# A change to a kernel

A Trainium2 kernel in Tile. Each change is traced through the code before it is run; then its result is given, and at the end why.

## The inputs

From the reference program:

~~~python
kernel_name = 'mk_gnn_resnorm_d4_gnn_r8_95ef42'
~~~

The reference program's inputs, by name, type and shape:

~~~text
x: float32 [12500, 128]
src: int32 [200000]
dst: int32 [200000]
edge_weight: float32 [200000]
L1_gnn_W_conv: float32 [128, 128]
L1_gnn_b_conv: float32 [128]
L1_gnn_gate_W: float32 [128, 64]
L1_gnn_gate_b: float32 [64]
L1_gnn_W1: float32 [64, 128, 256]
L1_gnn_b1: float32 [64, 256]
L1_gnn_W2: float32 [64, 256, 128]
L1_gnn_b2: float32 [64, 128]
L1_gnn_bn_gamma: float32 [128]
L1_gnn_bn_beta: float32 [128]
L3_gnn_W1: float32 [128, 128]
L3_gnn_b1: float32 [128]
L3_gnn_W2: float32 [128, 128]
L3_gnn_b2: float32 [128]
L3_gnn_Wres: float32 [128, 128]
L3_gnn_bres: float32 [128]
~~~

## The kernel

This version passes the check below. Parts that the changes do not touch are left out, as marked.

~~~python
from contextlib import ExitStack
import numpy as np
import concourse.bass as bass
import concourse.tile as tile
from concourse import mybir
from concourse._compat import with_exitstack
# ... lines 7 to 12 stand in the diff
AX = mybir.AxisListType
PSUM = bass.MemoryType.PSUM
DRAM = bass.MemoryType.DRAM
P = 128
N = 12500
D = 128
NT = 98
NP = NT * P
LAST = N - (NT - 1) * P
E = 200000
EC = 1564
EP = P * EC
NBLK = EP // P
NK = 13
NCH = NK * P
PAD = NP
W0 = D + 2
NE = 64
TOPK = 2
HID = 256
CAP = 2 * -(-N * TOPK // NE)
TT = 112
NTT = 7
SL = TT * NTT
DUMP = NE * SL
# ... lines 38 to 43 stand in the diff
    V, S, G, T, Y = nc.vector, nc.scalar, nc.gpsimd, nc.tensor, nc.sync
    const = ctx.enter_context(tc.tile_pool(name="const", bufs=1))
    dram = ctx.enter_context(tc.tile_pool(name="dram", bufs=1, space=DRAM))
    jp = const.tile([P, P], I32, name="jp")
    G.iota(jp, pattern=[[1, P]], base=0, channel_multiplier=-1)
    iota_i = const.tile([P, P], I32, name="iota_i")
    G.iota(iota_i, pattern=[[1, P]], base=0, channel_multiplier=0)
    iota = const.tile([P, P], F32, name="iota")
    V.tensor_copy(iota, iota_i)
    iota_b = const.tile([P, P], BF16, name="iota_b")
    V.tensor_copy(iota_b, iota_i)
    ident = const.tile([P, P], F32, name="ident")
    V.tensor_scalar(ident, jp, 0.0, None, op0=OP.is_equal)
    below = const.tile([P, P], F32, name="below")
    V.tensor_scalar(below, jp, 0.0, None, op0=OP.is_gt)
    below_b = const.tile([P, P], BF16, name="below_b")
    V.tensor_copy(below_b, below)
    ones = const.tile([P, P], F32, name="ones")
    V.memset(ones, 1.0)
    ones_b = const.tile([P, P], BF16, name="ones_b")
    V.memset(ones_b, 1.0)
    def column(name):
        t = const.tile([P, 1], F32, name="c_" + name)
        Y.dma_start(t, a[name].rearrange("(p o) -> p o", o=1))
        return t
    def row(name, n=D):
        t = const.tile([P, n], F32, name="r_" + name)
        Y.dma_start(t, a[name].partition_broadcast(P))
        return t
    def matrix(name, n=D):
        t = const.tile([P, n], F32, name="m_" + name)
        Y.dma_start(t, a[name])
        return t
# ... lines 77 to 82 stand in the diff
    odeg = const.tile([P, NT], F32, name="odeg")
    inv = const.tile([P, NT], F32, name="inv")
# ... lines 85 to 93 stand in the diff
        shape = list(v.shape)
        s = pool.tile(shape, F32, name=tag + "_s")
        r = pool.tile(shape, F32, name=tag + "_r")
        S.activation(s, v, AF.Sqrt)
        V.reciprocal(r, s)
        V.tensor_mul(r, r, v)
# ... lines 100 to 102 left out
    def newton_rsqrt(pool, v, tag):
        shape = list(v.shape)
        s = pool.tile(shape, F32, name=tag + "_s")
        r = pool.tile(shape, F32, name=tag + "_r")
        S.activation(s, v, AF.Sqrt)
# ... lines 108 to 110 left out
        V.tensor_scalar(s, s, -0.5, 1.5, op0=OP.mult, op1=OP.add)
        V.tensor_mul(r, r, s)
        return r
    def bc(v, n):
        return v[:, :, None].to_broadcast([P, v.shape[1], n])
    def layernorm(pool, z, o):
        g = z.shape[1]
        m = pool.tile([P, g], F32, name="ln_m")
        V.tensor_reduce(m, z, AX.X, OP.add)
        V.tensor_scalar_mul(m, m, -1.0 / D)
        zc = pool.tile([P, g, D], F32, name="ln_zc")
        V.tensor_tensor(zc, z, bc(m, D), OP.add)
        sq = pool.tile([P, g, D], F32, name="ln_sq")
        S.activation(sq, zc, AF.Square)
        v = pool.tile([P, g], F32, name="ln_v")
        V.tensor_reduce(v, sq, AX.X, OP.add)
        V.tensor_scalar(v, v, 1.0 / D, LN_EPS, op0=OP.mult, op1=OP.add)
        r = newton_rsqrt(pool, v, "ln")
        V.tensor_tensor(o, zc, bc(r, D), OP.mult)
    def node_rows(table, t0, t1):
        return table[t0 * P:t1 * P, :].rearrange("(t p) f -> p t f", p=P)
# ... lines 132 to 182 stand in the diff
        with tc.tile_pool(name=f"rank{i}", bufs=1) as rk, tc.tile_pool(name=f"rps{i}", bufs=1, space=PSUM) as rps:
            h = rk.tile([P, NB1], F32, name="h")
            V.tensor_sub(h[:, 0:NT], hv[:, 1:NT + 1], hv[:, 0:NT])
            V.tensor_scalar(h[:, NT:NB1], hv[:, NT:NB1], -1.0, float(EC), op0=OP.mult, op1=OP.add)
            b_ps = rps.tile([P, NB1], F32, name="b_ps")
            T.matmul(b_ps, below, h, start=True, stop=True)
            carry = rk.tile([P, NB1], F32, name="carry")
            V.tensor_tensor(carry, cum[:, 0:NB1], b_ps, OP.add)
            keep = rk.tile([P, NB1, KB], BF16, name="keep")
            V.memset(keep, 1.0)
            V.memset(keep[:, :, 0:1], 0.0)
            oh = rk.tile([P, NB1, KB], F32, name="oh")
            oh0 = rk.tile([P, NB1], F32, name="oh0")
            inc = rk.tile([P, NB1, KB], F32, name="inc")
            pos = rk.tile([P, KB], F32, name="pos")
            rows = packed[i].rearrange("r (j k) -> (r j) k", k=3)
            for c in range(0, EC, KB):
                V.tensor_tensor(oh, hi[:, None, c:c + KB].to_broadcast([P, NB1, KB]),
                                bc(iota[:, 0:NB1], KB), OP.is_equal)
                V.tensor_copy(oh0, oh[:, :, 0])
                V.tensor_add(oh[:, :, 0], oh[:, :, 0], carry)
                V.tensor_tensor_scan(inc.rearrange("p b k -> p (b k)"), keep.rearrange("p b k -> p (b k)"),
                                     oh.rearrange("p b k -> p (b k)"), 0.0, OP.mult, OP.add)
                V.tensor_copy(carry, inc[:, :, KB - 1])
                V.tensor_copy(oh[:, :, 0], oh0)
                V.tensor_mul(oh, oh, inc)
                V.tensor_reduce(pos, oh.rearrange("p b k -> p k b"), AX.X, OP.add)
                V.tensor_scalar_add(pos_i[:, c:c + KB], pos, -1.0)
                for k in range(c, c + KB):
                    st = G.indirect_dma_start(
                        out=rows, out_offset=bass.IndirectOffsetOnAxis(ap=pos_i[:, k:k + 1], axis=0),
                        in_=pack[:, k, :], in_offset=None)
# ... lines 215 to 229 stand in the diff
            V.tensor_scalar_min(row[:, k * P:(k + 1) * P], tp[:, 1 - key, :], float(NP - 1))
# ... lines 231 to 242 stand in the diff
        dst_i = pa.tile([P, EC], I32, name="dst_i")
        w_f = pa.tile([P, EC], F32, name="w_f", tag="spare")
        Y.dma_start(src_i, a["src"][0:EP].rearrange("(p c) -> p c", c=EC))
        S.dma_start(dst_i, a["dst"][0:EP].rearrange("(p c) -> p c", c=EC))
        Y.dma_start(w_f, a["edge_weight"].rearrange("(p c) -> p c", c=EC))
        V.memset(X[:, NT - 1, :], 0.0)
        for g in range(0, NT, GM):
            g1 = min(g + GM, NT - 1)
            Y.dma_start(X[:, g:g1, :], node_rows(a["x"], g, g1))
        Y.dma_start(X[:LAST, NT - 1, :], a["x"][(NT - 1) * P:N, :])
        pack = pa.tile([P, EC, 3], F32, name="pack")
        V.tensor_copy(pack[:, :, 0], src_i)
        V.tensor_copy(pack[:, :, 1], dst_i)
        S.copy(pack[:, :, 2], w_f)
        V.tensor_scalar(src_i, src_i, 7, None, op0=OP.logical_shift_right)
        s_hi = pa.tile([P, EC], BF16, name="s_hi")
        V.tensor_copy(s_hi, src_i)
        nxt_i = pa.tile([P, EC], I32, name="nxt_i", tag="spare")
        V.tensor_scalar(nxt_i, dst_i, P - 1, None, op0=OP.bitwise_and)
        V.tensor_copy(d_lo, nxt_i)
# ... lines 263 to 270 stand in the diff
                Y.dma_start(nxt_i, a["dst"][1:EP + 1].rearrange("(p c) -> p c", c=EC))
                V.tensor_scalar(nxt_i, nxt_i, 7, None, op0=OP.logical_shift_right)
                V.tensor_tensor(nxt_i, dst_i, nxt_i, OP.is_gt)
                V.tensor_reduce(hv[:, NT + 1:NT + 2], nxt_i, AX.X, OP.add)
# ... lines 275 to 285 stand in the diff
            S.activation(sq, X[:, g:g + GM, :], AF.Square)
            V.tensor_reduce(ss[:, g:g + GM], sq, AX.X, OP.add)
        sm = pa.tile([P, NT], F32, name="sm")
        V.tensor_scalar_max(sm, ss, EPS * EPS)
        un = newton_sqrt(pa, sm, "un")
        th = pa.tile([P, NT], F32, name="th")
        S.activation(th, un, AF.Tanh)
# ... lines 293 to 296 left out
        V.tensor_scalar(ss, ss, -1.0, 1.0, op0=OP.mult, op1=OP.add)
        V.tensor_scalar_max(ss, ss, EPS)
        V.reciprocal(ss, ss)
        V.tensor_scalar_mul(ss, ss, 2.0)
        V.tensor_mul(th, th, ss)
        V.tensor_scalar_add(ss, ss, -1.0)
        for g in range(0, NT, GM):
            tb = wk.tile([P, GM, D + 1], F32, name="tb")
# ... lines 305 to 359 stand in the diff
                    hi = hp.tile([P, 4, NT], BF16, name="hi")
                    V.tensor_tensor(hi, bc(d_hi[:, c0:c0 + 4], NT),
# ... lines 362 to 373 stand in the diff
        p = pool.tile([P, NT], F32, name="at_p")
        V.tensor_scalar_mul(p, u, 1.0 / 13.0)
        for k in (11, 9, 7, 5, 3):
            V.scalar_tensor_tensor(p, p, 1.0 / k, u, op0=OP.add, op1=OP.mult)
        V.scalar_tensor_tensor(p, p, 1.0, z, op0=OP.add, op1=OP.mult)
        q = pool.tile([P, NT], F32, name="at_q")
        V.tensor_scalar(q, z, -1.0, 1.0, op0=OP.mult, op1=OP.add)
        V.reciprocal(q, q)
        V.scalar_tensor_tensor(q, z, 1.0, q, op0=OP.add, op1=OP.mult)
        r = pool.tile([P, NT], F32, name=tag)
        S.activation(r, q, AF.Ln)
        V.tensor_scalar_mul(r, r, 0.5)
        V.tensor_sub(p, p, r)
        V.tensor_scalar(q, z, 0.25, None, op0=OP.is_lt)
# ... lines 388 to 392 left out
    with tc.tile_pool(name="f0", bufs=1) as pf, tc.tile_pool(name="f0w", bufs=2) as wk:
# ... lines 394 to 396 left out
        sg = pf.tile([P, NT], F32, name="sg")
        V.tensor_scalar(sg, den, 0.0, None, op0=OP.is_ge)
# ... lines 399 to 407 left out
            sq = wk.tile([P, GM, D], F32, name="sq0")
# ... lines 409 to 415 left out
        at = artanh(pf, z, "at1")
        sc = pf.tile([P, NT], F32, name="sc")
        S.activation(sc, at, AF.Tanh, scale=0.5)
# ... lines 419 to 425 left out
        at = artanh(pf, z, "at2")
        V.reciprocal(vn, vn)
        V.tensor_mul(at, at, vn)
        V.tensor_mul(sc, sc, at)
        dm = pf.tile([P, NT], F32, name="dm")
        V.tensor_scalar_max(dm, deg, 1.0)
        V.tensor_copy(inv, newton_rsqrt(pf, dm, "dm"))
        for g in range(0, NT, GM):
            zz = wk.tile([P, GM, D], F32, name="zz")
# ... lines 435 to 447 stand in the diff
    gate_b = row("L1_gnn_gate_b", NE)
    bn_g = row("L1_gnn_bn_gamma")
    bn_b = row("L1_gnn_bn_beta")
    m_w1 = matrix("L3_gnn_W1")
    m_w2 = matrix("L3_gnn_W2")
    m_wr = matrix("L3_gnn_Wres")
# ... lines 454 to 460 stand in the diff
        run = pm.tile([P, NE], F32, name="run")
        V.memset(run, 0.0)
        dump = pm.tile([P, NT, TOPK], F32, name="dump")
        dump_i = pm.tile([P, NT, TOPK], I32, name="dump_i")
        G.iota(dump_i.rearrange("p t k -> p (t k)"), pattern=[[P, NT * TOPK]], base=DUMP, channel_multiplier=1)
        V.tensor_copy(dump, dump_i)
        with tc.tile_pool(name="rt", bufs=2) as wk, tc.tile_pool(name="rtb", bufs=2, space=PSUM) as pb, \
                tc.tile_pool(name="rts", bufs=2, space=PSUM) as psm:
            iota_e = iota[:, None, 0:NE].to_broadcast([P, GM, NE])
            for t0 in range(0, NT, GM):
                acc = A3[:, t0:t0 + GM, 0:D]
                V.tensor_tensor(acc, acc, bc(inv[:, t0:t0 + GM], D), OP.mult)
                pt = pb.tile([P, 8, P], F32, name="pt")
                for i in range(GM):
                    T.transpose(pt[:, i, :], A3[:, t0 + i, 0:D], ident)
                aT = wk.tile([P, GM, P], F32, name="aT")
                S.copy(aT, pt[:, 0:GM, :])
                pn = pb.tile([P, 8, P], F32, name="pt")
                T.matmul(pn[:, 0:4, :], w_conv, aT[:, 0:4, :], start=True, stop=True)
                T.matmul(pn[:, 4:GM, :], w_conv, aT[:, 4:GM, :], start=True, stop=True)
# ... lines 481 to 493 left out
                hot = wk.tile([P, TOPK, GM, NE], F32, name="hot")
# ... lines 495 to 546 left out
        with tc.tile_pool(name="ex", bufs=3) as wk, tc.tile_pool(name="exb", bufs=2, space=PSUM) as pb, \
                tc.tile_pool(name="exh", bufs=2, space=PSUM) as ph_, tc.tile_pool(name="exc", bufs=1) as pc:
# ... lines 549 to 588 left out
        with tc.tile_pool(name="cm", bufs=12) as wk:
            for t in range(NT):
                for k in range(TOPK):
                    yk = wk.tile([P, D], F32, name="yk")
                    G.indirect_dma_start(out=yk, out_offset=None, in_=ybuf[:, :],
                                         in_offset=bass.IndirectOffsetOnAxis(ap=come[:, t, k:k + 1], axis=0))
                    o = A3[:, t, 0:D]
                    V.scalar_tensor_tensor(o, yk, gates[:, t, k:k + 1], o, op0=OP.mult, op1=OP.add)
    with tc.tile_pool(name="bn", bufs=1) as pf, tc.tile_pool(name="bnw", bufs=2) as wk, \
            tc.tile_pool(name="bnp", bufs=1, space=PSUM) as pp:
        def node_mean(get, name):
            ps = pp.tile([P, 4, D], F32, name=name + "_ps")
# ... lines 601 to 609 left out
        for g in range(0, NT, GM):
            zc = A3[:, g:g + GM, 0:D]
            V.tensor_tensor(zc, zc, mean[:, None, :].to_broadcast([P, GM, D]), OP.subtract)
        def squares(t, n, r):
            sq = wk.tile([P, 4, D], F32, name="bsq")
            S.activation(sq[:r, 0:n, :], A3[:r, t:t + n, 0:D], AF.Square)
# ... lines 616 to 620 left out
        inn = const.tile([P, NT], F32, name="inn")
        outn = const.tile([P, NT], F32, name="outn")
        for o, dg in ((inn, deg), (outn, odeg)):
            d1 = pf.tile([P, NT], F32, name="d1")
            V.tensor_scalar(d1, dg, 1.0, 1.0, op0=OP.add, op1=OP.max)
            V.tensor_copy(o, newton_rsqrt(pf, d1, "d1"))
        for g in range(0, NT, GM):
            zz = wk.tile([P, GM, D], F32, name="zz")
            V.tensor_tensor(zz, A3[:, g:g + GM, 0:D], mul[:, None, :].to_broadcast([P, GM, D]), OP.mult)
            V.tensor_tensor(zz, zz, bn_b[:, None, :].to_broadcast([P, GM, D]), OP.add)
            V.tensor_add(zz, zz, X[:, g:g + GM, :])
# ... lines 632 to 639 stand in the diff
            zz = wk.tile([P, GM, D], F32, name="zz")
            V.tensor_tensor(zz, xg, bc(inn[:, g:g + GM], D), OP.mult)
            V.tensor_tensor(zz, zz, A3[:, g:g + GM, 0:D], OP.add)
# ... lines 643 to 650 stand in the diff
        V.tensor_add(bias, r_b2, r_br)
        for t0 in range(0, NT, GM):
            xg = X[:, t0:t0 + GM, :]
            hg = A3[:, t0:t0 + GM, 0:D]
            V.tensor_tensor(hg, hg, xg, OP.add)
            both = []
            for name, get in (("h", lambda t: A3[:, t, 0:D]), ("x", lambda t: X[:, t, :])):
                pt = pp.tile([P, 8, P], F32, name="pt")
                for i in range(GM):
                    T.transpose(pt[:, i, :], get(t0 + i), ident)
                tT = wk.tile([P, GM, P], F32, name=name + "T")
                S.copy(tT, pt[:, 0:GM, :])
                both.append(tT)
            hT, xT = both
            pu = pp.tile([P, 8, P], F32, name="pt")
            T.matmul(pu[:, 0:4, :], m_w1, hT[:, 0:4, :], start=True, stop=True)
            T.matmul(pu[:, 4:GM, :], m_w1, hT[:, 4:GM, :], start=True, stop=True)
            uT = wk.tile([P, GM, P], F32, name="uT")
            S.activation(uT, pu[:, 0:GM, :], AF.Relu, bias=c_b1)
# ... lines 670 to 703 left out
~~~

## The check

Each version is built for the chip and then run in the instruction-level simulator with its race detector on. The run must end, and the outputs must be finite and agree with the reference within bounds. A version can fail by a data race, a semaphore race, a deadlock, NaN or inf, wrong values, a read of memory that it has not written, or a refusal by the build. The simulator fills memory that was never written with NaN and refuses most reads of bytes that still belong to an earlier tile. Tile gives a tile its slot at its first write; tiles of one tag take their slots in the order in which the code first writes them, while other ready work may be reordered; a deadlock over slots is found when the kernel is built.

## Change 1, to the kernel above

~~~diff
--- before.py
+++ after.py
@@ -7,6 +7,8 @@
 from concourse.bass import ds
 F32 = mybir.dt.float32
 BF16 = mybir.dt.bfloat16
+FP16 = mybir.dt.float16
+I16 = mybir.dt.int16
 I32 = mybir.dt.int32
 AF = mybir.ActivationFunctionType
 OP = mybir.AluOpType
@@ -38,6 +40,40 @@
 EPS = 1e-15
 LN_EPS = 1e-5
 GM = 7
+RB = 18
+NBLK0 = NT * RB + 2
+HT = 24
+HC = HT * P
+HB = 9
+NS = 7
+NKL = 7
+NL = NKL * P
+WC = 16
+NW = NL // WC
+WT = 4
+BANK = 512
+MAXC = 256
+def windows(nodes):
+    m = 200000.0 * nodes / N
+    out = []
+    for j in range(HB):
+        lo = hi = None
+        for q in range(int(4 * m) + 1):
+            x, y = q / 4.0, N * (q / 4.0 / m) ** 2
+            if x + 5.0 * x ** 0.5 <= P * j:
+                lo = y
+            if hi is None and x - 5.0 * x ** 0.5 >= P * (j + 1):
+                hi = y
+        lo = 0 if j == 0 else min(HC, int(lo // 64 * 64))
+        hi = HC if hi is None else min(HC, int(-(-hi // 64) * 64))
+        if lo == 0 and hi > BANK // 2:
+            hi = max(hi, BANK)
+        if hi - lo > 2048:
+            lo, hi = (lo + hi) // 2 // 64 * 64 - 1024, (lo + hi) // 2 // 64 * 64 + 1024
+        out.append((lo, hi))
+    return out
+WIN = windows(P)
+WIN_LAST = windows(LAST)
 @with_exitstack
 def gnn_kernel(ctx: ExitStack, tc: tile.TileContext, a, out: bass.AP):
     nc = tc.nc
@@ -77,6 +113,9 @@
     e_row = const.tile([P, NCH], I32, name="e_row")
     e_loc = const.tile([P, NCH], F32, name="e_loc")
     e_off = const.tile([1, NCH], I32, name="e_off")
+    l_slot = e_off[:, 0:NL]
+    l_base = e_off[:, NL:NL + NW]
+    fast_i = const.tile([P, 1], I32, name="fast_i")
     d_lo = const.tile([P, EC], BF16, name="d_lo")
     d_hi = const.tile([P, EC], BF16, name="d_hi")
     deg = const.tile([P, NT], F32, name="deg")
@@ -85,9 +124,12 @@
     xpool = ctx.enter_context(tc.tile_pool(name="x", bufs=1))
     X = xpool.tile([P, NT, D], F32, name="X")
     table0 = dram.tile([NP, D + 1], F32, name="table0")
-    tables = [dram.tile([NP, D], F32, name=f"table{i}") for i in (1, 2, 3)]
-    packed = [dram.tile([NBLK, 3 * P], F32, name=f"packed{i}") for i in (0, 1)]
+    tables = [dram.tile([NP, 3 * D], BF16, name=f"table{i}") for i in (1, 2, 3)]
+    packed = [dram.tile([n, 3 * P], F32, name=f"packed{i}") for i, n in ((0, NBLK0), (1, NBLK))]
     off_d = [dram.tile([NK, P], I32, name=f"off_d{i}") for i in (0, 1)]
+    slot_d = dram.tile([NKL, P], I32, name="slot_d")
+    base_d = dram.tile([NKL, P // WC], I32, name="base_d")
+    counts = dram.tile([NT, P, HC], BF16, name="counts")
     buf = dram.tile([DUMP + NT * TOPK * P, D], F32, name="buf")
     ybuf = dram.tile([DUMP, D], F32, name="ybuf")
     def newton_sqrt(pool, v, tag):
@@ -132,51 +174,78 @@
     def count_below(hi, hv, seen):
         for b in range(1, NT + 1):
             V.tensor_scalar(seen, hi, float(b), None, op0=OP.is_lt, op1=OP.add, accum_out=hv[:, b:b + 1])
-    def chunks(pool, pps, cum, i, off):
-        cum_i = pool.tile([P, NT + 2], I32, name=f"cum_i{i}")
-        V.tensor_copy(cum_i, cum)
-        first_i = pool.tile([P, NT], I32, name="first_i")
-        V.tensor_scalar(first_i, cum_i[:, 0:NT], 7, None, op0=OP.logical_shift_right)
-        last_i = pool.tile([P, NT], I32, name="last_i")
-        V.tensor_scalar_add(last_i, cum_i[:, 1:NT + 1], float(P - 1))
-        V.tensor_scalar(last_i, last_i, 7, None, op0=OP.logical_shift_right)
-        nb = pool.tile([P, NT], F32, name="nb")
-        V.tensor_tensor(nb, last_i, first_i, OP.subtract)
-        some = pool.tile([P, NT], F32, name="some")
-        V.tensor_tensor(some, cum[:, 1:NT + 1], cum[:, 0:NT], OP.is_gt)
+    def chunks(pool, pps, start, count, nblk, nk, keep=None):
+        s_i = pool.tile([P, NT], I32, name="ck_s")
+        V.tensor_copy(s_i, start)
+        first_i = pool.tile([P, NT], I32, name="ck_first")
+        V.tensor_scalar(first_i, s_i, 7, None, op0=OP.logical_shift_right)
+        last = pool.tile([P, NT], F32, name="ck_last")
+        V.tensor_tensor(last, start, count, OP.add)
+        V.tensor_scalar_add(last, last, float(P - 1))
+        V.tensor_copy(s_i, last)
+        V.tensor_scalar(s_i, s_i, 7, None, op0=OP.logical_shift_right)
+        nb = pool.tile([P, NT], F32, name="ck_nb")
+        V.tensor_tensor(nb, s_i, first_i, OP.subtract)
+        some = pool.tile([P, NT], F32, name="ck_some")
+        V.tensor_scalar(some, count, 0.0, None, op0=OP.is_gt)
         V.tensor_mul(nb, nb, some)
-        end = pool.tile([P, NT], F32, name="end")
+        if keep is not None:
+            V.tensor_mul(nb, nb, keep)
+        end = pool.tile([P, NT], F32, name="ck_end")
         V.tensor_tensor_scan(end, ones[:, 0:NT], nb, 0.0, OP.mult, OP.add)
-        shift = pool.tile([P, NT], F32, name="shift")
+        shift = pool.tile([P, NT], F32, name="ck_shift")
         V.tensor_sub(shift, nb, end)
         V.tensor_tensor(shift, shift, first_i, OP.add)
-        ci_i = pool.tile([P, NK], I32, name="ci_i")
+        ci_i = pool.tile([P, NK], I32, name="ck_ci_i")
         G.iota(ci_i, pattern=[[P, NK]], base=0, channel_multiplier=1)
-        ci = pool.tile([P, NK], F32, name="ci")
+        ci = pool.tile([P, NK], F32, name="ck_ci")
         V.tensor_copy(ci, ci_i)
-        cmpt = pool.tile([P, NK, NT], F32, name="cmpt")
-        V.tensor_tensor(cmpt, end[:, None, :].to_broadcast([P, NK, NT]), bc(ci, NT), OP.is_le)
-        tl = pool.tile([P, NK], F32, name=f"tl{i}")
-        V.tensor_reduce(tl, cmpt, AX.X, OP.add)
-        V.tensor_scalar_min(tl, tl, float(NT - 1))
-        V.tensor_tensor(cmpt, iota[:, None, 0:NT].to_broadcast([P, NK, NT]), bc(tl, NT), OP.is_equal)
-        V.tensor_tensor(cmpt, cmpt, shift[:, None, :].to_broadcast([P, NK, NT]), OP.mult)
-        blk = pool.tile([P, NK], F32, name="blk")
-        V.tensor_reduce(blk, cmpt, AX.X, OP.add)
-        V.tensor_add(blk, blk, ci)
-        V.tensor_scalar_min(blk, blk, float(NBLK - 1))
-        blk_i = pool.tile([P, NK], I32, name=f"blk_i{i}")
-        V.tensor_copy(blk_i, blk)
+        cmpt = pool.tile([P, NK, NT], F32, name="ck_cmpt")
+        V.tensor_tensor(cmpt[:, 0:nk], end[:, None, :].to_broadcast([P, nk, NT]), bc(ci[:, 0:nk], NT), OP.is_le)
+        tl = pool.tile([P, NK], F32, name="ck_tl")
+        V.tensor_reduce(tl[:, 0:nk], cmpt[:, 0:nk], AX.X, OP.add)
+        V.tensor_scalar_min(tl[:, 0:nk], tl[:, 0:nk], float(NT - 1))
+        V.tensor_tensor(cmpt[:, 0:nk], iota[:, None, 0:NT].to_broadcast([P, nk, NT]), bc(tl[:, 0:nk], NT),
+                        OP.is_equal)
+        V.tensor_tensor(cmpt[:, 0:nk], cmpt[:, 0:nk], shift[:, None, :].to_broadcast([P, nk, NT]), OP.mult)
+        blk = pool.tile([P, NK], F32, name="ck_blk")
+        V.tensor_reduce(blk[:, 0:nk], cmpt[:, 0:nk], AX.X, OP.add)
+        V.tensor_add(blk[:, 0:nk], blk[:, 0:nk], ci[:, 0:nk])
+        V.tensor_scalar_min(blk[:, 0:nk], blk[:, 0:nk], float(nblk - 1))
+        blk_i = pool.tile([P, NK], I32, name="ck_blk_i")
+        V.tensor_copy(blk_i[:, 0:nk], blk[:, 0:nk])
+        return tl, blk_i, end
+    def offsets(pool, pps, tl, width, i, off):
         to = pool.tile([P, NK], F32, name="to")
-        V.tensor_scalar_mul(to, tl, float(W0))
-        V.tensor_scalar_mul(tl, tl, float(P))
+        V.tensor_scalar_mul(to, tl, float(width))
         to_ps = pps.tile([NK, P], F32, name="to_ps")
         T.transpose(to_ps, to, ident)
         to_i = pool.tile([NK, P], I32, name="to_i")
         V.tensor_copy(to_i, to_ps)
         Y.dma_start(off_d[i], to_i)
         Y.dma_start(off, off_d[i].rearrange("k p -> (k p)").rearrange("(o c) -> o c", o=1))
-        return cum_i, tl, blk_i
+    def window_slots(pool, pps, tl, bad):
+        t_ps = pps.tile([NKL, P], F32, name="t_ps")
+        T.transpose(t_ps, tl[:, 0:NKL], ident)
+        t = pool.tile([NKL, P // WC, WC], F32, name="ws_t")
+        V.tensor_copy(t.rearrange("k w c -> k (w c)"), t_ps)
+        base = pool.tile([NKL, P // WC], F32, name="ws_base")
+        V.tensor_reduce(base, t, AX.X, OP.min)
+        V.tensor_scalar_min(base, base, float(NT - WT))
+        V.tensor_tensor(t, t, base[:, :, None].to_broadcast([NKL, P // WC, WC]), OP.subtract)
+        over = pool.tile([NKL, P], F32, name="ws_over")
+        V.tensor_scalar(over, t.rearrange("k w c -> k (w c)"), float(WT - 1), None, op0=OP.is_gt)
+        V.tensor_reduce(bad[0:NKL], over, AX.X, OP.add)
+        V.tensor_scalar(t, t, float(WT - 1), float(P), op0=OP.min, op1=OP.mult)
+        V.tensor_scalar_mul(base, base, float(P))
+        t_i = pool.tile([NKL, P], I32, name="ws_t_i")
+        V.tensor_copy(t_i, t.rearrange("k w c -> k (w c)"))
+        b_i = pool.tile([NKL, P // WC], I32, name="ws_b_i")
+        V.tensor_copy(b_i, base)
+        Y.dma_start(slot_d, t_i)
+        Y.dma_start(l_slot, slot_d.rearrange("k p -> (k p)").rearrange("(o c) -> o c", o=1))
+        Y.dma_start(base_d, b_i)
+        Y.dma_start(l_base, base_d.rearrange("k p -> (k p)").rearrange("(o c) -> o c", o=1))
     def rank_and_store(hi, hv, cum, pack, pos_i, i):
         KB = 17
         NB1 = NT + 1
@@ -215,15 +284,17 @@
                     if k:
                         tc.declare_no_dep(st.ins, group=f"rank{i}", reason="each edge has a row of its own")
                     tc.add_to_no_dep_group(f"rank{i}", st.ins)
-    def take_chunks(wk, pps, tl, blk_i, i, row, loc, wgt):
+    def take_chunks(pool, wk, pps, tl, blk_i, i, nk, row, loc, wgt):
         key = i
-        for k in range(NK):
+        n0 = pool.tile([P, NK], F32, name="tc_n0")
+        V.tensor_scalar_mul(n0[:, 0:nk], tl[:, 0:nk], float(P))
+        for k in range(nk):
             gt = wk.tile([P, 3 * P], F32, name="gt")
             G.indirect_dma_start(out=gt, out_offset=None, in_=packed[i][:, :],
                                  in_offset=bass.IndirectOffsetOnAxis(ap=blk_i[:, k:k + 1], axis=0))
             g3 = wk.tile([P, 3, P], F32, name="g3")
             V.tensor_copy(g3, gt.rearrange("p (j k) -> p k j", k=3))
-            V.tensor_scalar(g3[:, key, :], g3[:, key, :], tl[:, k:k + 1], None, op0=OP.subtract)
+            V.tensor_scalar(g3[:, key, :], g3[:, key, :], n0[:, k:k + 1], None, op0=OP.subtract)
             tp = pps.tile([P, 3, P], F32, name="tp", bufs=2)
             for j in range(3 if wgt is not None else 2):
                 T.transpose(tp[:, j, :], g3[:, j, :], ident)
@@ -231,12 +302,84 @@
             S.copy(loc[:, k * P:(k + 1) * P], tp[:, key, :])
             if wgt is not None:
                 S.copy(wgt[:, k * P:(k + 1) * P], tp[:, 2, :])
+    def count_edges(bad, cum):
+        with tc.tile_pool(name="ce", bufs=1) as pc, tc.tile_pool(name="cew", bufs=2) as wk, \
+                tc.tile_pool(name="ced", bufs=8) as dp, \
+                tc.tile_pool(name="cet", bufs=1, space=PSUM) as tp_, \
+                tc.tile_pool(name="ceb", bufs=5, space=PSUM) as bp:
+            hs = pc.tile([P, NT, HB], F32, name="hs")
+            hd = pc.tile([P, NT, HB], F32, name="hd")
+            for k in range(NT // NS):
+                gt = wk.tile([NS * RB, 3 * P], F32, name="ce_gt")
+                Y.dma_start(gt, packed[0][k * NS * RB:(k + 1) * NS * RB, :])
+                g2 = wk.tile([NS * RB, 2, P], F32, name="ce_g2")
+                V.tensor_copy(g2, gt.rearrange("p (j k) -> p k j", k=3)[:, 0:2, :])
+                tp = tp_.tile([P, 2, P], F32, name="ce_tp")
+                for j in range(2):
+                    T.transpose(tp[:, j, 0:NS * RB], g2[:, j, :], ident[:NS * RB, :NS * RB])
+                for j, o in ((0, hs), (1, hd)):
+                    S.copy(o[:, k * NS:(k + 1) * NS, :],
+                           tp[:, j, 0:NS * RB].rearrange("p (s b) -> p s b", b=RB)[:, :, 0:HB])
+            first_i = pc.tile([P, NT, HB], I32, name="ce_first_i")
+            G.iota(first_i, pattern=[[P, NT], [0, HB]], base=0, channel_multiplier=0)
+            first = pc.tile([P, NT, HB], F32, name="ce_first")
+            V.tensor_copy(first, first_i)
+            V.tensor_sub(hs, hs, first)
+            for j in range(HB):
+                for t, (lo, hi) in ((slice(0, NT - 1), WIN[j]), (slice(NT - 1, NT), WIN_LAST[j])):
+                    d, m = hd[:, t, j:j + 1], first[:, t, j:j + 1]
+                    V.tensor_scalar(m, d, float(lo), None, op0=OP.is_ge)
+                    V.scalar_tensor_tensor(m, d, float(hi), m, op0=OP.is_lt, op1=OP.mult)
+                    V.tensor_scalar_add(d, d, float(-lo))
+            found = pc.tile([P, 1], F32, name="found")
+            V.tensor_reduce(found, first.rearrange("p t b -> p (t b)"), AX.X, OP.add)
+            f_ps = tp_.tile([P, 1], F32, name="f_ps")
+            T.matmul(f_ps, ones, found, start=True, stop=True)
+            V.tensor_tensor(bad[:, 0:1], f_ps, cum[:, HT:HT + 1], OP.not_equal)
+            iota_h = pc.tile([P, 2048], FP16, name="iota_h")
+            ih_i = pc.tile([P, 2048], I16, name="ih_i")
+            G.iota(ih_i, pattern=[[1, 2048]], base=0, channel_multiplier=0)
+            V.tensor_copy(iota_h, ih_i)
+            out_ps = tp_.tile([P, NT], F32, name="out_ps")
+            for s in range(NT):
+                win = WIN_LAST if s == NT - 1 else WIN
+                used = [j for j in range(HB) if win[j][1] > win[j][0]]
+                at = wk.tile([P, HC], BF16, name="ce_at")
+                sel, to = {}, {}
+                for j in used:
+                    w = win[j][1] - win[j][0]
+                    sel[j] = dp.tile([P, P], BF16, name="ce_s", bufs=18)
+                    V.tensor_scalar(sel[j], iota_b, hs[:, s, j:j + 1], None, op0=OP.is_equal)
+                    to[j] = dp.tile([P, 2048], BF16, name="ce_d")
+                    V.tensor_scalar(to[j][:, 0:w], iota_h[:, 0:w], hd[:, s, j:j + 1], None, op0=OP.is_equal)
+                for j in range(HB):
+                    if j in used:
+                        T.matmul(out_ps[:, s:s + 1], sel[j], ones_b[:, 0:1], start=(j == used[0]), stop=(j == used[-1]))
+                for n in range(HC // BANK):
+                    c0, c1 = n * BANK, (n + 1) * BANK
+                    js = [j for j in used if win[j][0] < c1 and win[j][1] > c0]
+                    whole = [j for j in js if win[j][0] <= c0 and win[j][1] >= c1]
+                    js.remove(whole[0])
+                    js = [whole[0]] + js
+                    ps = bp.tile([P, BANK], F32, name="ce_ps")
+                    for j in js:
+                        a, b = max(win[j][0], c0), min(win[j][1], c1)
+                        T.matmul(ps[:, a - c0:b - c0], sel[j], to[j][:, a - win[j][0]:b - win[j][0]],
+                                 start=(j == js[0]), stop=(j == js[-1]))
+                    S.copy(at[:, c0:c1], ps)
+                Y.dma_start(counts[s], at)
+            many = pc.tile([P, NT], F32, name="many")
+            V.tensor_scalar(many, out_ps, float(MAXC), None, op0=OP.is_gt)
+            V.tensor_reduce(bad[:, 1:2], many, AX.X, OP.add)
     layer0 = ctx.enter_context(ExitStack())
     ep0 = layer0.enter_context(tc.tile_pool(name="edges0", bufs=1))
     s_row = ep0.tile([P, NCH], I32, name="s_row")
     s_loc = ep0.tile([P, NCH], F32, name="s_loc")
     s_w = ep0.tile([P, NCH], F32, name="s_w")
     s_off = ep0.tile([1, NCH], I32, name="s_off")
+    fits = ep0.tile([P, 1], F32, name="fits")
+    bad = ep0.tile([P, 8], F32, name="bad")
+    V.memset(bad, 0.0)
     with tc.tile_pool(name="ea", bufs=1) as pa, tc.tile_pool(name="eps", bufs=1, space=PSUM) as pps, \
             tc.tile_pool(name="l0p", bufs=2) as wk:
         src_i = pa.tile([P, EC], I32, name="src_i")
@@ -263,8 +406,13 @@
         V.tensor_scalar(dst_i, dst_i, 7, None, op0=OP.logical_shift_right)
         V.tensor_copy(d_hi, dst_i)
         seen = pa.tile([P, EC], BF16, name="seen")
-        info = []
-        for i, hi, off in ((0, s_hi, s_off), (1, d_hi, e_off)):
+        blank = pa.tile([P, P, 3], F32, name="blank")
+        V.memset(blank, float(PAD))
+        V.memset(blank[:, :, 2:3], 0.0)
+        for r in range(0, NBLK0, P):
+            n = min(P, NBLK0 - r)
+            Y.dma_start(packed[0][r:r + n, :], blank[:n].rearrange("p r k -> p (r k)"))
+        for i, hi in ((0, s_hi), (1, d_hi)):
             hv = pa.tile([P, NT + 2], F32, name=f"hv{i}")
             V.memset(hv, 0.0)
             if i == 1:
@@ -275,11 +423,22 @@
             count_below(hi, hv, seen)
             cum_ps = pps.tile([P, NT + 2], F32, name="cum_ps")
             T.matmul(cum_ps, ones, hv, start=True, stop=True)
-            cum = pa.tile([P, NT + 2], F32, name=f"cum{i}")
+            cum = ep0.tile([P, NT + 2], F32, name=f"cum{i}")
             V.tensor_copy(cum, cum_ps)
+            count = ep0.tile([P, NT], F32, name=f"count{i}")
+            V.tensor_sub(count, cum[:, 1:NT + 1], cum[:, 0:NT])
             if i == 0:
-                rank_and_store(hi, hv, cum, pack, src_i, 0)
-            info.append((hv, cum) + chunks(pa, pps, cum, i, off))
+                most = pa.tile([P, 1], F32, name="most")
+                V.tensor_reduce(most, count, AX.X, OP.max)
+                V.tensor_scalar(fits, most, float(RB * P), None, op0=OP.is_le)
+                own = pa.tile([P, NT + 1], F32, name="own")
+                V.tensor_scalar_mul(own, iota[:, 0:NT + 1], float(RB * P))
+                V.tensor_sub(own, own, cum[:, 0:NT + 1])
+                V.scalar_tensor_tensor(own, own, fits, cum[:, 0:NT + 1], op0=OP.mult, op1=OP.add)
+                rank_and_store(hi, hv, own, pack, src_i, 0)
+                tl, blk_i, _ = chunks(pa, pps, own[:, 0:NT], count, NBLK0, NK)
+                offsets(pa, pps, tl, W0, 0, s_off)
+                take_chunks(pa, wk, pps, tl, blk_i, 0, NK, s_row, s_loc, s_w)
         ss = pa.tile([P, NT], F32, name="ss")
         for g in range(0, NT, GM):
             sq = wk.tile([P, GM, D], F32, name="sq")
@@ -305,55 +464,72 @@
             V.tensor_tensor(tb[:, :, 0:D], X[:, g:g + GM, :], bc(th[:, g:g + GM], D), OP.mult)
             V.tensor_copy(tb[:, :, D:D + 1], ss[:, g:g + GM, None])
             Y.dma_start(node_rows(table0, g, g + GM), tb)
-        hv, cum, cum_i, _, _ = info[1]
-        ungrouped = nc.values_load(cum_i[0:1, NT + 1:NT + 2], min_val=0, max_val=EP)
+        ung_i = pa.tile([P, 1], I32, name="ung_i")
+        V.tensor_copy(ung_i, cum[:, NT + 1:NT + 2])
+        ungrouped = nc.values_load(ung_i[0:1, 0:1], min_val=0, max_val=EP)
         with tc.If(ungrouped > 0) as branch:
             rank_and_store(d_hi, hv, cum, pack, dst_i, 1)
         with branch.Else():
             Y.dma_start(packed[1].rearrange("r w -> (r w)").rearrange("(p x) -> p x", p=P),
                         pack.rearrange("p c k -> p (c k)"))
-        take_chunks(wk, pps, info[0][3], info[0][4], 0, s_row, s_loc, s_w)
-        take_chunks(wk, pps, info[1][3], info[1][4], 1, e_row, e_loc, None)
-    def edge_sums(ACC, table, row, loc, off, wgt=None):
-        weighted = wgt is not None
-        width = D + 1 if weighted else D
-        cols = W0 if weighted else D
+    count_edges(bad, cum)
+    with tc.tile_pool(name="eb", bufs=1) as pa, tc.tile_pool(name="ebp", bufs=1, space=PSUM) as pps:
+        light = pa.tile([P, NT], F32, name="light")
+        V.tensor_scalar(light, iota[:, 0:NT], float(HT), None, op0=OP.is_ge)
+        tl, blk_i, end = chunks(pa, pps, cum[:, 0:NT], count, NBLK, NKL, keep=light)
+        window_slots(pa, pps, tl, bad[:, 2:3])
+        V.tensor_scalar(bad[:, 3:4], end[:, NT - 1:NT], float(NL), None, op0=OP.is_gt)
+        V.tensor_scalar(bad[:, 4:5], fits, -1.0, 1.0, op0=OP.mult, op1=OP.add)
+        bad_ps = pps.tile([P, 8], F32, name="bad_ps")
+        T.matmul(bad_ps, ones, bad, start=True, stop=True)
+        nbad = pa.tile([P, 1], F32, name="nbad")
+        V.tensor_reduce(nbad, bad_ps, AX.X, OP.add)
+        V.tensor_scalar(nbad, nbad, 0.0, None, op0=OP.is_equal)
+        V.tensor_copy(fast_i, nbad)
+        fast = nc.values_load(fast_i[0:1, 0:1], min_val=0, max_val=1)
+        with tc.If(fast > 0) as branch:
+            with tc.tile_pool(name="ec", bufs=1) as pc, tc.tile_pool(name="ecp", bufs=1, space=PSUM) as pp, \
+                    tc.tile_pool(name="ecw", bufs=2) as wk:
+                take_chunks(pc, wk, pp, tl, blk_i, 1, NKL, e_row, e_loc, None)
+        with branch.Else():
+            with tc.tile_pool(name="ed", bufs=1) as pc, tc.tile_pool(name="edp", bufs=1, space=PSUM) as pp, \
+                    tc.tile_pool(name="edw", bufs=2) as wk:
+                tl, blk_i, _ = chunks(pc, pp, cum[:, 0:NT], count, NBLK, NK)
+                offsets(pc, pp, tl, D, 1, e_off)
+                take_chunks(pc, wk, pp, tl, blk_i, 1, NK, e_row, e_loc, None)
+    def edge_sums0(ACC, table, row, loc, off, wgt):
         with tc.tile_pool(name="gat", bufs=16) as gp, tc.tile_pool(name="hot", bufs=4) as hp, \
                 tc.tile_pool(name="msg", bufs=1) as mp, tc.tile_pool(name="eps", bufs=6, space=PSUM) as ep, \
                 tc.tile_pool(name="ops", bufs=1, space=PSUM) as op_:
             V.memset(ACC, 0.0)
             NM = 8
-            if weighted:
-                ms = mp.tile([P, NM, W0], F32, name="ms")
-                V.memset(ms, 1.0)
-                step = 7 * D
-                zero = mp.tile([P, step], F32, name="zero")
-                V.memset(zero, 0.0)
-                bz = buf[0:DUMP, :].rearrange("(p r) f -> p (r f)", p=P)
-                for r in range(0, DUMP // P * D, step):
-                    Y.dma_start(bz[:, r:r + step], zero)
-                d_ps = op_.tile([P, NT], F32, name="d_ps")
+            ms = mp.tile([P, NM, W0], F32, name="ms")
+            V.memset(ms, 1.0)
+            step = 7 * D
+            zero = mp.tile([P, step], F32, name="zero")
+            V.memset(zero, 0.0)
+            bz = buf[0:DUMP, :].rearrange("(p r) f -> p (r f)", p=P)
+            for r in range(0, DUMP // P * D, step):
+                Y.dma_start(bz[:, r:r + step], zero)
+            d_ps = op_.tile([P, NT], F32, name="d_ps")
             for c0 in range(0, NCH, 4):
                 _, at = nc.values_load_multi_w_load_instructions(
                     off[0:1, c0:c0 + 4], engines=[mybir.EngineType.DVE], min_val=0, max_val=(NT - 1) * W0,
                     skip_runtime_bounds_check_because="clamped to the last node tile on the chip")
                 for i in range(4):
                     c = c0 + i
-                    g = gp.tile([P, width], F32, name="g")
+                    g = gp.tile([P, D + 1], F32, name="g")
                     G.indirect_dma_start(out=g, out_offset=None, in_=table[:, :],
                                          in_offset=bass.IndirectOffsetOnAxis(ap=row[:, c:c + 1], axis=0))
-                    if weighted:
-                        m = ms[:, c % NM, :]
-                        S.activation(m[:, 0:width], g, AF.Copy, scale=wgt[:, c:c + 1])
-                    else:
-                        m = g
+                    m = ms[:, c % NM, :]
+                    S.activation(m[:, 0:D + 1], g, AF.Copy, scale=wgt[:, c:c + 1])
                     oh = hp.tile([P, P], F32, name="oh")
                     V.tensor_scalar(oh, iota, loc[:, c:c + 1], None, op0=OP.is_equal)
-                    ps = ep.tile([P, cols], F32, name="ps")
+                    ps = ep.tile([P, W0], F32, name="ps")
                     T.matmul(ps, oh, m, start=True, stop=True)
-                    o = ACC[:, ds(at[i], cols)]
+                    o = ACC[:, ds(at[i], W0)]
                     V.tensor_tensor(o, o, ps, OP.add)
-                if weighted and c0 < EC:
+                if c0 < EC:
                     lo = hp.tile([P, 4, P], BF16, name="lo")
                     V.tensor_tensor(lo, bc(d_lo[:, c0:c0 + 4], P),
                                     iota_b[:, None, :].to_broadcast([P, 4, P]), OP.is_equal)
@@ -362,12 +538,109 @@
                                     iota_b[:, None, 0:NT].to_broadcast([P, 4, NT]), OP.is_equal)
                     for i in range(4):
                         T.matmul(d_ps, lo[:, i, :], hi[:, i, :], start=(c0 + i == 0), stop=(c0 + i == EC - 1))
-            if weighted:
-                V.tensor_copy(deg, d_ps)
+            V.tensor_copy(deg, d_ps)
+    def parts(pool, z):
+        g = z.shape[1]
+        t = pool.tile([P, g, 3, D], BF16, name="parts")
+        rest = pool.tile([P, g, D], F32, name="rest", tag="ln_sq")
+        S.copy(t[:, :, 0, :], z)
+        V.tensor_tensor(rest, z, t[:, :, 0, :], OP.subtract)
+        S.copy(t[:, :, 1, :], rest)
+        V.tensor_tensor(rest, rest, t[:, :, 1, :], OP.subtract)
+        S.copy(t[:, :, 2, :], rest)
+        return t.rearrange("p g k f -> p g (k f)")
+    def slow_sums(ACC, table):
+        with tc.tile_pool(name="sgat", bufs=16) as gp, tc.tile_pool(name="shot", bufs=4) as hp, \
+                tc.tile_pool(name="seps", bufs=6, space=PSUM) as ep:
+            V.memset(ACC, 0.0)
+            for c0 in range(0, NCH, 4):
+                _, at = nc.values_load_multi_w_load_instructions(
+                    e_off[0:1, c0:c0 + 4], engines=[mybir.EngineType.DVE], min_val=0, max_val=(NT - 1) * D,
+                    skip_runtime_bounds_check_because="clamped to the last node tile on the chip")
+                for i in range(4):
+                    c = c0 + i
+                    g = gp.tile([P, 3, D], BF16, name="sg")
+                    G.indirect_dma_start(out=g.rearrange("p k f -> p (k f)"), out_offset=None, in_=table[:, :],
+                                         in_offset=bass.IndirectOffsetOnAxis(ap=e_row[:, c:c + 1], axis=0))
+                    oh = hp.tile([P, P], BF16, name="soh")
+                    V.tensor_scalar(oh, iota_b, e_loc[:, c:c + 1], None, op0=OP.is_equal)
+                    ps = ep.tile([P, D], F32, name="sps")
+                    for k in range(3):
+                        T.matmul(ps, oh, g[:, k, :], start=(k == 0), stop=(k == 2))
+                    o = ACC[:, ds(at[i], D)]
+                    V.tensor_tensor(o, o, ps, OP.add)
+    def fast_sums(ACC, table):
+        ET = mybir.EngineType
+        with tc.tile_pool(name="fgat", bufs=8) as gp, tc.tile_pool(name="fhot", bufs=4) as hp, \
+                tc.tile_pool(name="fcnt", bufs=3) as cp, tc.tile_pool(name="fden", bufs=2) as dp, \
+                tc.tile_pool(name="feps", bufs=2, space=PSUM) as ep, \
+                tc.tile_pool(name="fdps", bufs=1, space=PSUM) as dps:
+            A2 = ACC.rearrange("p (t f) -> p t f", f=D)
+            nb = HC // BANK
+            zeros_b = dp.tile([P, BANK], BF16, name="zeros_b", bufs=1)
+            V.memset(zeros_b, 0.0)
+            V.memset(ACC[:, HC:], 0.0)
+            dense = [dps.tile([P, BANK], F32, name=f"dense{n}") for n in range(nb)]
+            def product(s):
+                a = cp.tile([P, HC], BF16, name="fc_a")
+                Y.dma_start(a, counts[s])
+                x = cp.tile([P, 3, D], BF16, name="fc_x")
+                Y.dma_start(x.rearrange("p k f -> p (k f)"), table[s * P:(s + 1) * P, :])
+                for k in range(3):
+                    for n in range(nb):
+                        T.matmul(dense[n], x[:, k, :], a[:, n * BANK:(n + 1) * BANK],
+                                 start=(s == 0 and k == 0), stop=(s == NT - 1 and k == 2))
+            with tc.manual_schedule(engines={ET.DVE, ET.PE, ET.Activation, ET.Pool}):
+                done = 0
+                for w in range(NW):
+                    c0 = w * WC
+                    g = []
+                    for q in range(WC // 4):
+                        g.append(gp.tile([P, 4, 3, D], BF16, name="fg"))
+                        for i in range(4):
+                            c = c0 + q * 4 + i
+                            G.indirect_dma_start(out=g[q][:, i].rearrange("p k f -> p (k f)"), out_offset=None,
+                                                 in_=table[:, :],
+                                                 in_offset=bass.IndirectOffsetOnAxis(ap=e_row[:, c:c + 1], axis=0))
+                    hot = hp.tile([P, WC, P], BF16, name="fh")
+                    for i in range(WC):
+                        V.tensor_scalar(hot[:, i, :], iota_b, e_loc[:, c0 + i:c0 + i + 1], None, op0=OP.is_equal)
+                    upto = min(NT, (w + 1) * 2)
+                    for s in range(done, upto):
+                        product(s)
+                    done = upto
+                    ps = ep.tile([P, WT * P], F32, name="fps")
+                    T.matmul(ps, zeros_b[:, 0:P], zeros_b, start=True, stop=False)
+                    for q in range(WC // 4):
+                        _, at = nc.values_load_multi_w_load_instructions(
+                            l_slot[0:1, c0 + q * 4:c0 + q * 4 + 4], engines=[ET.PE], min_val=0, max_val=(WT - 1) * P,
+                            skip_runtime_bounds_check_because="clamped to the window on the chip")
+                        for i in range(4):
+                            for k in range(3):
+                                T.matmul(ps[:, ds(at[i], P)], hot[:, q * 4 + i, :], g[q][:, i, k, :], start=False,
+                                         stop=(q == WC // 4 - 1 and i == 3 and k == 2))
+                    _, to = nc.values_load_multi_w_load_instructions(
+                        l_base[0:1, w:w + 1], engines=[ET.DVE], min_val=0, max_val=(NT - WT) * P,
+                        skip_runtime_bounds_check_because="clamped to the last window on the chip")
+                    o = ACC[:, ds(to[0], WT * P)]
+                    V.tensor_tensor(o, o, ps, OP.add)
+                for n in range(nb):
+                    t = dp.tile([P, BANK], F32, name="fd_t")
+                    S.copy(t, dense[n])
+                    ps = ep.tile([P, WT * P], F32, name="fps")
+                    for i in range(4):
+                        T.transpose(ps[:, i * P:(i + 1) * P], t[:, i * P:(i + 1) * P], ident)
+                    V.tensor_copy(ACC[:, n * BANK:(n + 1) * BANK], ps)
+    def edge_sums(ACC, table):
+        fast = nc.values_load(fast_i[0:1, 0:1], min_val=0, max_val=1)
+        with tc.If(fast > 0) as branch:
+            fast_sums(ACC, table)
+        with branch.Else():
+            slow_sums(ACC, table)
     acc0 = layer0.enter_context(tc.tile_pool(name="acc0", bufs=1))
     ACC = acc0.tile([P, NT * W0], F32, name="ACC0")
     A3 = ACC.rearrange("p (t f) -> p t f", f=W0)
-    edge_sums(ACC, table0, s_row, s_loc, s_off, s_w)
+    edge_sums0(ACC, table0, s_row, s_loc, s_off, s_w)
     def artanh(pool, z, tag):
         u = pool.tile([P, NT], F32, name="at_u")
         V.tensor_mul(u, z, z)
@@ -435,13 +708,13 @@
             V.tensor_tensor(zz, A3[:, g:g + GM, 0:D], bc(sc[:, g:g + GM], D), OP.mult)
             V.tensor_add(zz, zz, X[:, g:g + GM, :])
             layernorm(wk, zz, X[:, g:g + GM, :])
-            tb = wk.tile([P, GM, D], F32, name="tb1")
+            tb = wk.tile([P, GM, D], F32, name="tb1", tag="sq0")
             V.tensor_tensor(tb, X[:, g:g + GM, :], bc(inv[:, g:g + GM], D), OP.mult)
-            Y.dma_start(node_rows(tables[0], g, g + GM), tb)
+            Y.dma_start(node_rows(tables[0], g, g + GM), parts(wk, tb))
     layer0.close()
     accp = ctx.enter_context(tc.tile_pool(name="acc", bufs=1))
-    ACC = accp.tile([P, NT * W0], F32, name="ACC")
-    A3 = ACC.rearrange("p (t f) -> p t f", f=W0)
+    ACC = accp.tile([P, NT * D], F32, name="ACC")
+    A3 = ACC.rearrange("p (t f) -> p t f", f=D)
     w_conv = matrix("L1_gnn_W_conv")
     b_conv = column("L1_gnn_b_conv")
     gate_w = matrix("L1_gnn_gate_W", NE)
@@ -454,7 +727,7 @@
     c_b1 = column("L3_gnn_b1")
     r_b2 = row("L3_gnn_b2")
     r_br = row("L3_gnn_bres")
-    edge_sums(ACC, tables[0], e_row, e_loc, e_off)
+    edge_sums(ACC, tables[0])
     with tc.tile_pool(name="moe", bufs=1) as pm:
         gates = pm.tile([P, NT, TOPK], F32, name="gates")
         come = pm.tile([P, NT, TOPK], I32, name="come")
@@ -632,8 +905,8 @@
             layernorm(wk, zz, X[:, g:g + GM, :])
             tb = wk.tile([P, GM, D], F32, name="tb2")
             V.tensor_tensor(tb, X[:, g:g + GM, :], bc(inn[:, g:g + GM], D), OP.mult)
-            Y.dma_start(node_rows(tables[1], g, g + GM), tb)
-    edge_sums(ACC, tables[1], e_row, e_loc, e_off)
+            Y.dma_start(node_rows(tables[1], g, g + GM), parts(wk, tb))
+    edge_sums(ACC, tables[1])
     with tc.tile_pool(name="f2w", bufs=2) as wk:
         for g in range(0, NT, GM):
             xg = X[:, g:g + GM, :]
@@ -643,8 +916,8 @@
             V.tensor_tensor(zz, zz, bc(outn[:, g:g + GM], D), OP.mult)
             V.tensor_add(zz, zz, xg)
             layernorm(wk, zz, xg)
-            Y.dma_start(node_rows(tables[2], g, g + GM), xg)
-    edge_sums(ACC, tables[2], e_row, e_loc, e_off)
+            Y.dma_start(node_rows(tables[2], g, g + GM), parts(wk, xg))
+    edge_sums(ACC, tables[2])
     with tc.tile_pool(name="f3", bufs=1) as pf, tc.tile_pool(name="f3w", bufs=2) as wk, \
             tc.tile_pool(name="f3p", bufs=4, space=PSUM) as pp:
         bias = pf.tile([P, D], F32, name="bias")
~~~

### Trace

1. Diff, in order.
 - Dtypes, `windows()`, `WIN`, `WIN_LAST`.
 - `l_slot`/`l_base` become slices of `e_off`, and `fast_i` is added.
 - Tables become bf16 `[NP, 3*D]`; `packed[0]` has NBLK0=1766 rows; `slot_d`, `base_d`, `counts` are new.
 - `chunks` takes start/count/nk; `offsets` is split out and `window_slots` is new; `take_chunks` gains nk.
 - `count_edges` is new (8 PSUM banks).
 - Stage "ea" gets `blank`, `own`, `fits`.
 - Stage "eb" chooses a branch.
 - `edge_sums0`, `parts`, `slow_sums`, `fast_sums`, `edge_sums` replace the old sums.
 - ACC becomes NT*D wide.

2. `e_off` has 13*128=1664 columns. `l_slot` is 0:896 and `l_base` is 896:952 (NW=56), so both are inside. `window_slots` writes both by DMA before the `tc.If`. The Else branch rewrites all 1664, and only `slow_sums` reads them as offsets.

3. Do the scatters stay inside `packed[0]`? With `fits`=1, `own` is 2304*b. Tile 97 starts at 223488. Padding edges (200192-200000=192, bin 98) start at 225792 and end before 225984. The rows hold 1766*128=226048. Blocks never scattered to hold `blank` (PAD, PAD, 0), so `count_edges` reads written bytes: 14 loads of 126 rows cover 1764. The scatter at k=0 keeps its dependence on the blank writes; `declare_no_dep` names only the rank group. In bounds and initialised.

4. Are 1664 chunks enough for sources with aligned starts? A full tile has about 2048 edges, so 16 or 17 blocks; 97*16.5+11 is about 1612. It fits, with a spread of a few blocks.

5. `js.remove(whole[0])` needs a covering window for every bank. With m=2048, the windows by hand are: j0 (0,128), j1 (0,512) after the BANK rule, j2 (64,768), j3 (256,1216), j4 (448,1856), j5 (768,2560), j6 (1216,3072), j7 (1664,3072), j8 (2240,3072). Banks 0..5 are covered by j1, j3, j4, j5, j5, j6. For the last tile (m=1344): j0 (0,512), j1 (0,896), j2 (192,1728), j3 clipped to (704,2752), j4 (1152,3072), with j7 and j8 empty. Banks are covered by j0, j2, j2, j3, j3, j4. No index error, and the start matmul writes the whole bank before the partial ones accumulate.

6. Do nine `ce_d` tiles in 8 slots deadlock? For a full tile `to[8]` needs a slot that an earlier tile frees, such as that of `to[0]`. `to[0]` is read only by bank 0, whose list is j0..j4, and `sel[8]` is written before `to[8]` on VectorE. Bank 0 therefore runs without `to[8]`, frees `to[0]`, and `to[8]` is first needed at bank 4. `sel` has 18 slots for 9 per tile. No cycle.

7. PSUM in `count_edges`: ce_tp, f_ps, out_ps plus 5 ce_ps make 8 banks. `out_ps` groups are consecutive per column, so a later start clears bits only after earlier groups have ended; data stay, as the Trainium skill's PSUM page states. In `fast_sums`: 6 dense banks plus 2 `fps` make 8, after other PSUM pools have closed.

8. Selection arithmetic: padding src 12544-12416=128 never equals 0..127. `iota_h` reaches 2047, exact in fp16. `found` is compared with `cum[:, HT]` (the dst cum, last loop trip). Expected heavy edges per tile are about 1015 against 1152 slots, so the flag should stay clear, and otherwise the slow path runs.

9. Fast path: light edges number about 100860, 788 blocks plus at most about 74 boundary blocks, so under 896. Light tiles have about 1000 edges or more, so 16 chunks span at most 3 or 4 tiles. Chunks past the end have tl=97, slot at most 3, and blocks clamped at 1563. Block 1563 holds edges 200064 on, padding only, so the one-hot is zero.

10. `T.matmul(ps, zeros_b[:,0:P], zeros_b, start=True, ...)` writes the whole bank and sets its bits; the register-offset matmuls (at most 384+128=512) then add. `dense[n]` opens at s=0,k=0 and closes at s=97,k=2. `upto` reaches 98 at w=48, so all 98 products are issued. The result is [feature, dst], transposed into ACC columns 0:3072, while windows have base at least 24 and write columns from 3072, which were memset. Values agree.

11. Manual order on the four engines: Pool gathers w, VectorE one-hots w, PE products then windows w, VectorE add w. `fg` has 8 slots for 4 per window, `fh` 4, `fps` 2. Every wait points to earlier program order, and SP loads into three-slot tags are freed by earlier PE work. No cycle.

12. Space in "ea" with rank open, with 32-byte padding: const 36864 including late rows, X 50176, edges0 28352, pa 57792, l0p 20544, rank 18240; total 211968 against about 208 KiB. It fits by under 1 KiB from printed lines. In f0 the two-buffer tiles are 4*3584+5376=19712, so 39424; const+X+edges0+ACC0 is 166352, giving 205776 plus the f0 columns of 416 bytes each, some unseen. With about 20 columns this passes the limit only if the 5.5 KB of const tiles written after `layer0.close()` also count. The const figure above already includes them, so whether it fits hangs on the number of those columns. `fast_sums`: 137216+66816=204032.

13. Could step 12 have missed something in `parts`? `rest` shares `ln_sq` at equal size and `tb1` shares `sq0`, each with two slots and earlier users finished. Three bf16 parts restore fp32 closely, and multiplying by 0/1 or counts up to 256 is exact in bf16 (`MAXC` guards it).

14. Operand legality: GpSimd touches only SBUF and DRAM; PSUM reads are by VectorE and ScalarE; matmul pairs share bf16 or fp32; VectorE writes no PSUM.

15. Forecast: every suspicion closes on printed lines. The riskiest access is the accumulation at a register offset into `fps`, closed by the zero matmul that starts the bank. The residual risk is space in f0 and the unseen behaviour of the manual schedule.

Verdict before the run: it passes the check (chance of passing: 71 in 100).

### Result

The version passed the check. It also gave the right result on a Trainium2 chip.

## Why change 1 passed

A near version deadlocked:

~~~text
DeadlockException: Deadlock detected!
Tile ck_tl_20394 (needed by I-20395, InstTensorReduce from kernel.py::206) is waiting for a slot of tag 'ck_tl' (without tag= or offset=, a tile's tag is its name) of pool 'eb' (bufs=1); all of that tag's slots are held by ck_tl_20228.
If the tiles on a line above must be live at the same time, raise bufs= for their tag or give some of them another tag.
  line 970, in kernel: with tile.TileContext(nc) as tc:
~~~

From that version to this one:

~~~diff
--- before.py
+++ after.py
@@ -474,6 +474,5 @@
                         pack.rearrange("p c k -> p (c k)"))
     count_edges(bad, cum)
-    with tc.tile_pool(name="eb", bufs=1) as pa, tc.tile_pool(name="ebp", bufs=1, space=PSUM) as pps, \
-            tc.tile_pool(name="ebw", bufs=2) as wk:
+    with tc.tile_pool(name="eb", bufs=1) as pa, tc.tile_pool(name="ebp", bufs=1, space=PSUM) as pps:
         light = pa.tile([P, NT], F32, name="light")
         V.tensor_scalar(light, iota[:, 0:NT], float(HT), None, op0=OP.is_ge)
@@ -490,9 +489,13 @@
         fast = nc.values_load(fast_i[0:1, 0:1], min_val=0, max_val=1)
         with tc.If(fast > 0) as branch:
-            take_chunks(pa, wk, pps, tl, blk_i, 1, NKL, e_row, e_loc, None)
+            with tc.tile_pool(name="ec", bufs=1) as pc, tc.tile_pool(name="ecp", bufs=1, space=PSUM) as pp, \
+                    tc.tile_pool(name="ecw", bufs=2) as wk:
+                take_chunks(pc, wk, pp, tl, blk_i, 1, NKL, e_row, e_loc, None)
         with branch.Else():
-            tl, blk_i, _ = chunks(pa, pps, cum[:, 0:NT], count, NBLK, NK)
-            offsets(pa, pps, tl, D, 1, e_off)
-            take_chunks(pa, wk, pps, tl, blk_i, 1, NK, e_row, e_loc, None)
+            with tc.tile_pool(name="ed", bufs=1) as pc, tc.tile_pool(name="edp", bufs=1, space=PSUM) as pp, \
+                    tc.tile_pool(name="edw", bufs=2) as wk:
+                tl, blk_i, _ = chunks(pc, pp, cum[:, 0:NT], count, NBLK, NK)
+                offsets(pc, pp, tl, D, 1, e_off)
+                take_chunks(pc, wk, pp, tl, blk_i, 1, NK, e_row, e_loc, None)
     def edge_sums0(ACC, table, row, loc, off, wgt):
         with tc.tile_pool(name="gat", bufs=16) as gp, tc.tile_pool(name="hot", bufs=4) as hp, \
~~~

The Else path could most easily have broken, because it calls `chunks` a second time in stage "eb", and every tile in `chunks` has a fixed name and therefore a fixed tag. The first call puts `ck_tl` and `ck_blk_i` in `eb` (bufs=1). Their readers include `take_chunks` inside `with tc.If(fast > 0)`.

In the near version Else also called `chunks(pa, ...)`. The message shows the InstTensorReduce I-20395 waiting for a `ck_tl` slot of `eb`, held by `ck_tl_20228`. The earlier `ck_` tags of that second call are not the ones reported. Their first tiles had all their readers before the If, while `tl` was still to be read in the sibling branch. That this reader kept the slot is the likely reason, since the message names the holder but not its reader.

The line that keeps the version right is `tl, blk_i, _ = chunks(pc, pp, ...)`, under pools `ed`, `edp` and `edw` opened inside Else. The second `ck_tl` takes a slot of `ed`, so it never waits for the first. The deciding rule, that tiles of one tag in a pool share that tag's `bufs` slots (here the pool's bufs=1), comes from the message. No program came from the near version. The passing version was also right on the chip.

The trace in hindsight. The forecast was right, but no step decided this hazard. Step 2 reached the If and Else and checked only `e_off`; neither it nor step 11 followed `ck_tl` through the second `chunks` call.

Step 9, "Light tiles have about 1000 edges or more", is false for tile 97: its 84 nodes take about 673 edges under the distribution in `windows`. Step 12, "const+X+edges0+ACC0 is 166352", is 166368 with the 32-byte padding that step used, since ACC0's 50960 becomes 50976. The same step's "the two-buffer tiles are 4*3584+5376=19712, so 39424" leaves out `ln_m`, `ln_v`, `ln_s` and `ln_r`, which `layernorm(wk, ...)` also puts in that pool: at 32 bytes each the two buffers come to 39680, and the sum 205776 becomes 206048.

Step 12's f0 total rested on left-out lines and a guess of about 20 columns, so step 15's "every suspicion closes on printed lines" says too much. The pass settles that space sufficed, that the manual schedule built, and that the outputs agreed on the tested input. It does not show which branch of `fast` ran.

To carry over. When a helper that allocates fixed-name tiles is called before a `tc.If` and again in its Else, check each tile of the first call that a branch still reads: the second call needs its own pool, another tag or a free slot of that tag.
